# A change to a kernel

A Trainium2 kernel in raw Bass. Each change is traced through the code before it is run; then its result is given, and at the end why.

## The inputs

The reference program's inputs, by name, type and shape:

~~~text
x: float32 [128, 64, 128]
ctx_1024: float32 [128, 64, 128]
L0_attn_Wq: float32 [128, 128]
L0_attn_Wk: float32 [128, 128]
L0_attn_Wv: float32 [128, 128]
L0_attn_Wo: float32 [128, 128]
L0_attn_omega: float32 [128, 64]
L0_attn_W1: float32 [128, 512]
L0_attn_b1: float32 [512]
L0_attn_W2: float32 [512, 128]
L0_attn_b2: float32 [128]
L0_attn_gamma: float32 [128]
L0_attn_beta: float32 [128]
L0_xattn_Wq: float32 [128, 128]
L0_xattn_Wk: float32 [128, 128]
L0_xattn_Wv: float32 [128, 128]
L0_ffn_wf: float32 [128, 128]
L0_ffn_uf: float32 [128, 128]
L0_ffn_bf: float32 [128]
L0_ffn_wi: float32 [128, 128]
L0_ffn_ui: float32 [128, 128]
L0_ffn_bi: float32 [128]
L0_ffn_wc: float32 [128, 128]
L0_ffn_uc: float32 [128, 128]
L0_ffn_bc: float32 [128]
L0_ffn_wo: float32 [128, 128]
L0_ffn_uo: float32 [128, 128]
L0_ffn_bo: float32 [128]
L0_ffn_in_c: float32 [128]
~~~

## The kernel

This version passes the check below. Parts that the changes do not touch are left out, as marked.

~~~python
from contextlib import ExitStack
import numpy as np
import concourse.bass as bass
from concourse import mybir
F32 = mybir.dt.float32
F32R = mybir.dt.float32r
ALU = mybir.AluOpType
ACT = mybir.ActivationFunctionType
AX = mybir.AxisListType
P = 128
SEQS, SEQ, D = 128, 64, 128
TOKENS = SEQS * SEQ
T = 2
BT = T * P
NB = TOKENS // BT
STEPS = BT // SEQ
HEADS, DH, M = 2, 64, 128
FC = 4
VW = D + 1
GT = 4
GV = 1
NG = TOKENS // (GT * P)
FEAT_EPS = 1e-6
LN_EPS = 1e-5
ATTN_LN_EPS = 1e6
GAMMA, THETA, SCALE_BASE = 0.96875, 10000.0, 512.0
W_COLS = [("aq_T", D), ("ak_T", D), ("av_T", D), ("ao", D), ("omega_T", M), ("aq", D), ("ak", D),
          ("w1", FC * P), ("w2", FC * P), ("b1", FC), ("gamma", 1), ("beta", 1), ("b2", D),
          ("rq", D), ("rk", D), ("rv", D), ("wf", D), ("wi", D), ("wc", D),
          ("uf", D), ("ui", D), ("uc", D), ("wo", D), ("uo", D), ("c0", 1), ("gate_b", 3)]
FRONT_COLS = 7 * D
C_COLS = [("ident", P), ("causal", P), ("decay", P), ("q_cos", SEQ), ("q_sin", SEQ),
          ("k_cos", SEQ), ("k_sin", SEQ)]
def offsets(cols):
    at, where = 0, {}
    for name, n in cols:
        where[name] = (at, at + n)
        at += n
    return where, at
def program(nc, x_rows, x_cols, ctx_cols, weights, out_bias, consts, out):
    wat, wn = offsets(W_COLS)
    cat, cn = offsets(C_COLS)
    LAST = NB + 3
    LOOP0 = 4
    U = 4
    LOOP1 = LOOP0 + (NB - LOOP0) // U * U
    AHEAD1 = LOOP0 + (NB - 1 - LOOP0) // U * U
    def live(b):
        return not isinstance(b, int) or 0 <= b < NB
    def last_mlp(i):
        return isinstance(i, int) and i == NB
    def last_retention(i):
        return isinstance(i, int) and i == NB + 1
    def last_recurrence(i):
        return isinstance(i, int) and i == NB + 2
    def nth(b, per, k):
        return b * per + k
    with ExitStack() as ctx:
        def sb(name, shape, dt=F32):
            return ctx.enter_context(nc.sbuf_tensor(name, shape, dt))
        def sem(name):
            return ctx.enter_context(nc.semaphore(name))
# ... lines 63 to 77 left out
        def w(name):
            return wts[:, wat[name][0]:wat[name][1]]
        def s(name, of):
            return of[:, split_at[name][0]:split_at[name][1]]
        def c(name):
            return con[:, cat[name][0]:cat[name][1]]
        ident = c("ident")
        def front_qk(of, h):
            return s("front", of)[:, 0:4 * P].rearrange("p (j h m) -> p j h m", j=2, h=HEADS)[:, :, h, :]
        def pairs(ap):
            return ap.rearrange("p (n two) -> p n two", two=2)
        def turned(table):
            return c(table).unsqueeze(1).broadcast_to([P, STEPS, SEQ])
# ... lines 91 to 96 left out
        ctxT = sb("ctxT", [P, BT])
        ctx_hi = sb("ctx_hi", [P, BT], F32R)
        ctx_lo = sb("ctx_lo", [P, BT], F32R)
# ... lines 100 to 140 left out
        gain = sb("gain", [P, SEQ])
        x2_all = sb("x2_all", [P, TOKENS])
        x2T_all = sb("x2T_all", [P, TOKENS])
        state2 = sb("state2", [P, 2, SEQ])
        add_hi = sb("add_hi", [P, D], F32R)
        add_lo = sb("add_lo", [P, D], F32R)
        ident_r = sb("ident_r", [P, P], F32R)
        e_h = sb("e_h", [P, 2, GT * D])
        e_st = sb("e_st", [P, 4, GT, 6])
        e_mv = sb("e_mv", [P, 4, GT, 2])
        e_ve = sb("e_ve", [P, 4, GT])
        e_rs = sb("e_rs", [P, 4, GT])
        e_nb = sb("e_nb", [P, 4, GT])
        GATE = ctx.enter_context(nc.psum_tensor("gate_banks", [P, 1024], F32))
        bank = [None, None] + [ctx.enter_context(nc.psum_tensor(f"bank{n}", [P, 512], F32)) for n in range(2, 5)]
        pair = ctx.enter_context(nc.psum_tensor("banks56", [P, 2, 512], F32))
        bank += [pair[:, 0, :], pair[:, 1, :], ctx.enter_context(nc.psum_tensor("bank7", [P, 512], F32))]
        Z = [bank[2], bank[4]]
        VQ = [bank[3], bank[5]]
        NORM_T, Q, HID, FEAT_T = bank[6], bank[3], [bank[6], bank[7]], [bank[2], bank[4]]
        RSC, Y, ASC, ROUT, K, V = bank[5], bank[3], bank[6], bank[7], bank[2], bank[4]
        NUM, X1_T, X2_T = [bank[5], bank[6]], bank[3], bank[7]
        BETA = bank[7]
        OUT_Z = bank[3:7]
        front_in, con_in, w_in, bo_in, xT_in, xa_in, xb_in, ctx_in = (sem(n) for n in (
            "front_in", "con_in", "w_in", "bo_in", "xT_in", "xa_in", "xb_in", "ctx_in"))
# ... lines 167 to 170 left out
        (proj_mm, gatex_mm, step_mm, norm_T, q_mm, hid_mm, feat_T, rsc_mm, y_mm, asc_mm,
         rout_mm, k_mm, v_mm, num_mm, x1_T, x2_T) = (sem(n) for n in (
             "proj_mm", "gatex_mm", "step_mm", "norm_T", "q_mm", "hid_mm", "feat_T",
             "rsc_mm", "y_mm", "asc_mm", "rout_mm", "k_mm", "v_mm", "num_mm", "x1_T", "x2_T"))
        (xhi_a, chi_a, sq_a, val_a, exp_a, nhi_a, hid_a, featT_a, v_a, x1T_a, x1hi_a, x2T_a,
         tanh_a, k_a, gbias_a) = (sem(n) for n in (
             "xhi_a", "chi_a", "sq_a", "val_a", "exp_a", "nhi_a", "hid_a", "featT_a", "v_a", "x1T_a",
             "x1hi_a", "x2T_a", "tanh_a", "k_a", "gbias_a"))
        (top_v, max_v, bias_v, parts_v, state_v, un_v, qmul_v, rw_v, s1_v, aw_v, s2_v, x1_v,
         den_v, rden_v, u0_v, u_v, x2_v, nlo_v) = (sem(n) for n in (
             "top_v", "max_v", "bias_v", "parts_v", "state_v", "un_v", "qmul_v", "rw_v",
             "s1_v", "aw_v", "s2_v", "x1_v", "den_v", "rden_v", "u0_v", "u_v", "x2_v",
             "nlo_v"))
        st_v = [sem(f"st{n}_v") for n in range(3)]
        mv_v = [sem(f"mv{n}_v") for n in range(3)]
        ve_p = [sem(f"ve{n}_p") for n in range(3)]
        rs_p = [sem(f"rs{n}_p") for n in range(3)]
        q_p, kmul_p, k_p, xb_p, keep_p, xlo_p, clo_p, x1lo_p, x2lo_p = (sem(n) for n in (
            "q_p", "kmul_p", "k_p", "xb_p", "keep_p", "xlo_p", "clo_p", "x1lo_p", "x2lo_p"))
        (f_st2, f_add_mm, f_hi, f_lo, f_z, f_tanh, f_s, f_sp, f_st, f_mv, f_ve, f_rs, f_nb, f_o, f_oa) = (
            sem(n) for n in ("f_st2", "f_add_mm", "f_hi", "f_lo", "f_z", "f_tanh", "f_s", "f_sp",
                             "f_st", "f_mv", "f_ve", "f_rs", "f_nb", "f_o", "f_oa"))
        stored = [sem("f_out0"), sem("f_out1")]
        def group(of, g, t0=0, t1=GT):
            return of[:, bass.ds(g * (GT * D) + t0 * D, (t1 - t0) * D)]
        block = ctx.enter_context(nc.Block())
        @block.sync
        def _(sp):
            sp.dma_start(wts[:, 0:FRONT_COLS], weights[:, 0:FRONT_COLS]).then_inc(front_in, 16)
            def step(j):
                if live(j):
                    b = j
                    if live(b - 1):
                        sp.wait_ge(xlo_p, nth(b - 1, 1, 1))
                    sp.dma_start(xT[:], x_cols[bass.ds(b, 1), :, :].rearrange("o p n -> (o p) n")
                                 ).then_inc(xT_in, 16)
                if live(j - 1):
                    b = j - 1
                    if live(b - 1):
                        sp.wait_ge(u_v, nth(b - 1, 1, 1))
                    sp.dma_start(x_attn[:].rearrange("p t d -> p (t d)"),
                                 x_rows[bass.ds(b, 1), :, :].rearrange("o p n -> (o p) n")
                                 ).then_inc(xa_in, 16)
                if live(j - 2):
                    b = j - 2
                    if live(b - 1):
                        sp.wait_ge(xb_p, nth(b - 1, 1, 1))
                    sp.dma_start(x_mlp[:].rearrange("p t d -> p (t d)"),
                                 x_rows[bass.ds(b, 1), :, :].rearrange("o p n -> (o p) n")
                                 ).then_inc(xb_in, 16)
                    if live(b - 1):
                        sp.wait_ge(v_mm, nth(b - 1, 1, 1))
                    sp.dma_start(ctxT[:], ctx_cols[bass.ds(b, 1), :, :].rearrange("o p n -> (o p) n")
                                 ).then_inc(ctx_in, 16)
            step(0)
            sp.dma_start(con[:], consts).then_inc(con_in, 16)
            sp.dma_start(wts[:, FRONT_COLS:], weights[:, FRONT_COLS:]).then_inc(w_in, 16)
            sp.dma_start(bo_row[:], out_bias).then_inc(bo_in, 16)
            for j in range(1, LOOP0):
                step(j)
            with sp.Fori(LOOP0, NB) as j:
                step(j)
            for j in range(NB, NB + 2):
                step(j)
            def store(g, odd):
                sp.wait_ge(f_o, g + 1)
                sp.wait_ge(f_oa, g + 1)
                sp.dma_start(out[bass.ds(g, 1), :, :].rearrange("o p n -> (o p) n"),
                             group(x2_all, g)).then_inc(stored[odd], 16)
            with sp.Fori(0, NG - 1, 2) as g:
                store(g, 0)
                store(g + 1, 1)
            for odd in range(2):
                sp.wait_ge(stored[odd], 16 * (NG // 2))
        @block.tensor
        def _(pe):
            pe.wait_ge(front_in, 16)
            for h in range(HEADS):
                r = slice(DH * h, DH * h + DH)
                pe.matmul(bank[2 + h][:, 0:P], w("aq_T")[r, :], w("omega_T")[r, :], start=True, stop=True)
                pe.matmul(bank[2 + h][:, P:2 * P], w("ak_T")[r, :], w("omega_T")[r, :], start=True, stop=True)
                pe.matmul(bank[2 + h][:, 2 * P:3 * P], w("av_T")[r, :], w("ao")[r, :],
                          start=True, stop=True).then_inc(prep_mm, 1)
            pe.wait_ge(front_hi, 1)
            pe.wait_ge(front_lo, 1)
            def three(dst, lhs_lo, lhs_hi, rhs_lo, rhs_hi, start=True):
                pe.matmul(dst, lhs_lo, rhs_hi, start=start, stop=False, skip_group_check=not start)
                pe.matmul(dst, lhs_hi, rhs_lo, start=False, stop=False, skip_group_check=not start)
                return pe.matmul(dst, lhs_hi, rhs_hi, start=False, stop=True, skip_group_check=not start)
            def front(b, t):
                if t == 0:
                    pe.wait_ge(xhi_a, nth(b, 1, 1))
                    pe.wait_ge(xlo_p, nth(b, 1, 1))
                if live(b - 2) and t == 0:
                    pe.wait_ge(k_a, nth(b - 2, 1, 1))
                if live(b - 2) and t == 1:
                    pe.wait_ge(v_a, nth(b - 2, 1, 1))
                r = slice(t * P, (t + 1) * P)
                w_lo, w_hi = s("front", sw_lo), s("front", sw_hi)
                three(Z[t][:], x_lo[:, r], x_hi[:, r], w_lo[:, 0:512], w_hi[:, 0:512])
            def front_rest(b, t):
# ... lines 272 to 276 left out
                w_lo, w_hi = s("front", sw_lo), s("front", sw_hi)
                pe.matmul(VQ[t][:], x_lo[:, r], w_hi[:, 512:1024], start=True, stop=False)
                pe.matmul(VQ[t][:], x_hi[:, r], w_lo[:, 512:1024], start=False, stop=False)
                if live(b - 1) and t == 1:
                    pe.wait_ge(un_v, nth(b - 1, 1, 1))
                    turn(NORM_T, u_n, norm_T)
                pe.matmul(VQ[t][:], x_hi[:, r], w_hi[:, 512:1024], start=False, stop=True).then_inc(proj_mm, 1)
            def gates_x(b):
                pe.wait_ge(gbias_a, nth(b, 1, 1))
                pe.wait_ge(x2T_a, nth(b, 1, 1))
                for part, moving in ((sw_lo, x2_hi), (sw_hi, x2_lo), (sw_hi, x2_hi)):
                    if moving is x2_lo:
                        pe.wait_ge(x2lo_p, nth(b, 1, 1))
                    for g in range(3):
                        pe.matmul(GATE[:, g * BT:(g + 1) * BT], s("gate_w", part)[:, g * D:(g + 1) * D], moving[:],
                                  start=False, stop=(part is sw_hi and moving is x2_hi), skip_group_check=True)
            def step(b, k):
                if not (isinstance(b, int) and b == 0 and k == 0):
                    pe.wait_ge(state_v, nth(b, STEPS, k))
                for g in range(3):
                    at = g * BT + k * SEQ
                    mm = pe.matmul(GATE[:, at:at + SEQ], gate_u[:, g, :], state[:],
                                   start=False, stop=True, skip_group_check=True)
                mm.then_inc(step_mm, 1)
            def turn(dst, src, done):
                for t in range(T):
                    mm = pe.transpose(dst[:, t * P:(t + 1) * P], src[:, t, :], ident)
                mm.then_inc(done, 1)
            def turn_features(b, t):
                pe.wait_ge(exp_a, nth(b, T, t + 1))
                for j in range(4):
                    mm = pe.transpose(FEAT_T[t][:, j * P:(j + 1) * P], feat[:, t, j * M:(j + 1) * M], ident)
                mm.then_inc(feat_T, 1)
            def queries(i):
                pe.wait_ge(x1lo_p, nth(i - 2, 1, 1))
                if live(i):
                    pe.wait_ge(sq_a, nth(i, T, 1))
                    pe.wait_ge(val_a, nth(i, T, 1))
                three(Q[:, 0:BT], s("rq", sw_lo), s("rq", sw_hi), x1_lo[:], x1_hi[:])
                three(Q[:, BT:2 * BT], s("rq_rot", sw_lo), s("rq_rot", sw_hi), x1_lo[:],
                      x1_hi[:]).then_inc(q_mm, 1)
            def tokens_part(g):
                if g >= 4:
                    pe.wait_ge(f_tanh, g - 3)
                for t in range(GT):
                    pe.matmul(OUT_Z[g % 4][:, t * D:(t + 1) * D], x2T_all[:, (g * GT + t) * P:(g * GT + t + 1) * P],
                              w("wo"), start=(t == 0), stop=False, skip_group_check=True)
            def mlp_second(b, half):
                pe.wait_ge(hid_a, nth(b, FC, 2 * half + 2))
                for f in (2 * half, 2 * half + 1):
                    for t in range(T):
                        mm = pe.matmul(Y[:, t * P:(t + 1) * P], hidden[:, f, t * P:(t + 1) * P],
                                       w("w2")[:, f * P:(f + 1) * P], start=(f == 0 and t == 0),
                                       stop=(f == FC - 1), skip_group_check=True)
                if half == 1:
                    mm.then_inc(y_mm, 1)
            def retention_scores(i):
                pe.wait_ge(q_p, nth(i - 2, 1, 1))
                pe.wait_ge(k_p, nth(i - 2, 1, 1))
                if live(i):
                    pe.wait_ge(sq_a, nth(i, T, 2))
                    pe.wait_ge(val_a, nth(i, T, 2))
                for t in range(T):
                    r = slice(t * P, (t + 1) * P)
                    mm = pe.matmul(RSC[:, r], kT[:, r], qT[:, r], start=True, stop=True)
                mm.then_inc(rsc_mm, 1)
            def retention_output(i):
                pe.wait_ge(rw_v, nth(i - 2, 1, 1))
                pe.wait_ge(v_a, nth(i - 2, 1, 1))
                for t in range(T):
                    mm = pe.matmul(ROUT[:, t * P:(t + 1) * P], ret_w[:, t, :], rv[:, t, :],
                                   start=True, stop=True)
                mm.then_inc(rout_mm, 1)
            def body(i):
# ... lines 351 to 433 left out
                if live(i - 1):
                    if isinstance(i, int) and i == 1:
                        pe.wait_ge(late_hi, 1)
                        pe.wait_ge(late_lo, 1)
                    pe.wait_ge(chi_a, nth(i - 1, 1, 1))
                    pe.wait_ge(clo_p, nth(i - 1, 1, 1))
                    three(K[:, 0:BT], s("rk", sw_lo), s("rk", sw_hi), ctx_lo[:], ctx_hi[:])
                    three(K[:, BT:2 * BT], s("rk_rot", sw_lo), s("rk_rot", sw_hi), ctx_lo[:],
                          ctx_hi[:]).then_inc(k_mm, 1)
                    for t in range(T):
                        mm = pe.matmul(V[:, t * P:(t + 1) * P], ctxT[:, t * P:(t + 1) * P], w("rv"),
# ... lines 445 to 471 left out
            def state_part(g):
                for part in (add_lo, add_hi):
                    mm = pe.matmul(OUT_Z[g % 4][:].rearrange("p (t d) -> p t d", t=GT), ident_r[:],
                                   part[:].unsqueeze(1).broadcast_to([P, GT, D]),
                                   start=False, stop=(part is add_hi), skip_group_check=True)
                mm.then_inc(f_z, 1)
# ... lines 478 to 480 left out
            pe.matmul(bank[2][:, 0:D], state2[:].rearrange("p a b -> p (a b)"), out_u[:],
                      start=False, stop=True).then_inc(f_add_mm, 1)
            tokens_part(3)
            pe.wait_ge(f_hi, 1)
# ... lines 485 to 491 left out
        def _(act):
            def front_parts():
                fw = s("front", sw_hi)
                act.wait_ge(front_in, 16)
                act.activation(fw[:, 6 * P:8 * P], wts[:, wat["aq"][0]:wat["ak"][1]], ACT.Copy)
                for h in range(HEADS):
                    act.wait_ge(prep_mm, h + 1)
                    act.activation(front_qk(sw_hi, h), bank[2 + h][:, 0:2 * P].rearrange("p (j m) -> p j m", j=2),
                                   ACT.Copy, scale=float(DH) ** -0.25)
                    ins = act.activation(fw[:, (4 + h) * P:(5 + h) * P], bank[2 + h][:, 2 * P:3 * P], ACT.Copy)
                    ins.then_inc(front_hi, 1)
            def late_parts():
                act.wait_ge(w_in, 16)
                act.activation(s("w1", sw_hi), w("w1"), ACT.Copy, scale=w("gamma")).then_inc(w1_hi, 1)
                for name in ("rk", "rq"):
                    act.activation(s(name, sw_hi), w(name), ACT.Copy)
                    src, dst = pairs(w(name)), pairs(s(name + "_rot", sw_hi))
                    act.activation(dst[:, :, 0], src[:, :, 1], ACT.Copy, scale=-1.0)
                    act.activation(dst[:, :, 1], src[:, :, 0], ACT.Copy)
                act.activation(s("gate_w", sw_hi)[:, 0:2 * D], wts[:, wat["wf"][0]:wat["wi"][1]], ACT.Copy, scale=0.5)
                act.activation(s("gate_w", sw_hi)[:, 2 * D:3 * D], w("wc"), ACT.Copy).then_inc(late_hi, 1)
            def squares(b, t):
                act.wait_ge(proj_mm, nth(b, T, t + 1))
                act.activation(qk_sq[:, t, :], VQ[t][:, 2 * P:4 * P], ACT.Square).then_inc(sq_a, 1)
                if live(b - 1):
                    act.wait_ge(num_mm, nth(b - 1, T, t + 1))
                act.activation(values[:, t, :, 0:D], VQ[t][:, 0:2 * P].rearrange("p (h d) -> p h d", h=HEADS),
                               ACT.Copy).then_inc(val_a, 1)
            def features(b, t, js=range(4)):
                if 0 in js:
                    act.wait_ge(bias_v, nth(b, T, t + 1))
                for j in js:
                    ins = act.activation(feat[:, t, j * M:(j + 1) * M], Z[t][:, j * P:(j + 1) * P], ACT.Exp,
                                         bias=z_bias[:, t, j:j + 1])
                if 3 in js:
                    ins.then_inc(exp_a, 1)
            def tanh(b, k):
                act.wait_ge(step_mm, nth(b, STEPS, k + 1))
                view = GATE[:, 0:3 * BT].rearrange("p (g n) -> p g n", g=3)
                act.activation(gates[:], view[:, :, k * SEQ:(k + 1) * SEQ], ACT.Tanh).then_inc(tanh_a, 1)
            def gate_biases(b):
                if live(b - 1):
                    act.wait_ge(tanh_a, nth(b - 1, STEPS, STEPS))
                act.activation(GATE[:, 0:3 * BT].rearrange("p (g n) -> p g n", g=3),
                               gate_b[:].unsqueeze(2).broadcast_to([P, 3, BT]), ACT.Copy).then_inc(gbias_a, 1)
            def x_part(b):
                act.wait_ge(xT_in, nth(b, 16, 16))
                if live(b - 1):
                    act.wait_ge(proj_mm, nth(b - 1, T, T))
                act.activation(x_hi[:], xT[:], ACT.Copy).then_inc(xhi_a, 1)
            def relu(b, f):
                if isinstance(b, int) and b == 0:
                    act.wait_ge(w1_lo, 1)
                act.wait_ge(hid_mm, nth(b, 2, f // 2 + 1))
                act.activation(hidden[:, f, :], HID[f // 2][:, (f % 2) * BT:(f % 2 + 1) * BT], ACT.Relu,
                               bias=b1[:, f:f + 1]).then_inc(hid_a, 1)
            def body(i):
                if isinstance(i, int) and i == 0:
                    x_part(0)
                    front_parts()
                if live(i):
# ... lines 553 to 560 left out
                if live(i):
                    features(i, 0, (2, 3))
                    squares(i, 1)
                if live(i - 1):
                    relu(i - 1, 0)
                    relu(i - 1, 1)
                if live(i):
                    features(i, 1)
                if live(i - 1):
                    relu(i - 1, 2)
                    relu(i - 1, 3)
                if live(i - 3):
                    tanh(i - 3, 1)
                if live(i):
                    for t in range(T):
                        act.wait_ge(feat_T, nth(i, T, t + 1))
                        act.activation(featT[:, t, :], FEAT_T[t][:], ACT.Copy, bias=FEAT_EPS,
                                       scale=float(M) ** -0.5).then_inc(featT_a, 1)
                if not (isinstance(i, int) and not live(i + 1)):
                    x_part(i + 1)
                if isinstance(i, int) and i == 0:
                    late_parts()
                if live(i - 1):
                    act.wait_ge(ctx_in, nth(i - 1, 16, 16))
                    if live(i - 2):
                        act.wait_ge(k_mm, nth(i - 2, 1, 1))
                    act.activation(ctx_hi[:], ctxT[:], ACT.Copy).then_inc(chi_a, 1)
                if live(i - 3):
                    tanh(i - 3, 2)
                if live(i - 1):
                    act.wait_ge(k_mm, nth(i - 1, 1, 1))
                    if live(i - 2):
                        act.wait_ge(kmul_p, nth(i - 2, 1, 1))
                    act.activation(k_two[:], K[:], ACT.Copy).then_inc(k_a, 1)
                    act.wait_ge(v_mm, nth(i - 1, 1, 1))
                    act.activation(rv[:].rearrange("p t d -> p (t d)"), V[:, 0:BT], ACT.Copy).then_inc(v_a, 1)
                    if last_mlp(i):
                        tanh(i - 3, 3)
                    act.wait_ge(x1_T, nth(i - 1, 1, 1))
                    act.activation(x1T[:], X1_T[:, 0:BT], ACT.Copy).then_inc(x1T_a, 1)
                    act.activation(x1_hi[:], X1_T[:, 0:BT], ACT.Copy).then_inc(x1hi_a, 1)
                if live(i - 3) and not last_mlp(i):
                    tanh(i - 3, 3)
                if live(i - 2):
                    act.wait_ge(x2_T, nth(i - 2, 1, 1))
                    act.activation(x2_hi[:], X2_T[:, 0:BT], ACT.Copy)
                    act.activation(x2T_all[:, bass.ds((i - 2) * BT, BT)], X2_T[:, 0:BT], ACT.Copy).then_inc(x2T_a, 1)
                if isinstance(i, int) and i == 2:
                    act.wait_ge(gates_marked, 1)
                if isinstance(i, int) and i == 2:
                    act.wait_ge(late_lo, 1)
                if live(i - 2):
                    gate_biases(i - 2)
            for i in range(LOOP0):
                body(i)
            with act.Fori(LOOP0, AHEAD1 - U + 1, U) as i:
                for n in range(U):
                    body(i + n)
            for i in range(AHEAD1, LAST):
                body(i)
            def last(g, n, scaled):
                act.wait_ge(f_z, g + 1)
                if scaled:
                    act.wait_ge(f_nb, g - 2)
                if scaled or g >= 2:
                    act.wait_ge(f_s, g - 1)
                    act.wait_ge(f_sp, g - 1)
                act.activation(e_h[:, n % 2, :], OUT_Z[n][:], ACT.Tanh).then_inc(f_tanh, 1)
                if scaled:
                    scale(g - 3, (n - 3) % 4)
            def scale(g, n):
                for t in range(GV, GT):
                    ins = act.activation(group(x2_all, g, t, t + 1), group(x2_all, g, t, t + 1), ACT.Identity,
                                         bias=e_nb[:, n, t:t + 1], scale=e_rs[:, n, t:t + 1])
                ins.then_inc(f_oa, 1)
            for g in range(4):
                last(g, g, g >= 3)
            with act.Fori(4, NG - 3, 4) as g:
                for n in range(4):
                    last(g + n, n, True)
            for g in range(NG - 3, NG):
                act.wait_ge(f_nb, g + 1)
                scale(g, g % 4)
        @block.vector
        def _(dve):
            for t in range(T):
                nc.vector.memset(values[:, t, :, D:VW], 1.0)
            dve.memset(ones_row[:], 1.0)
            dve.memset(minus_half[:], -0.5)
            dve.memset(ln_eps[:, 0, :], ATTN_LN_EPS)
            dve.memset(ln_eps[:, 1, :], LN_EPS)
            def less_hi(name, r, src, scale):
                dst = s(name, sw_lo)[:, r]
                return dve.scalar_tensor_tensor(dst, src, scale, s(name, sw_hi)[:, r].bitcast(F32),
                                                ALU.mult, ALU.subtract)
            def front_parts():
                for h in range(HEADS):
                    dve.wait_ge(front_hi, h + 1)
                    if h == 0:
                        less_hi("front", slice(6 * P, 8 * P), wts[:, wat["aq"][0]:wat["ak"][1]], 1.0)
                    dve.scalar_tensor_tensor(front_qk(sw_lo, h),
                                             bank[2 + h][:, 0:2 * P].rearrange("p (j m) -> p j m", j=2),
                                             float(DH) ** -0.25, front_qk(sw_hi, h).bitcast(F32),
                                             ALU.mult, ALU.subtract)
                    ins = dve.tensor_tensor(s("front", sw_lo)[:, (4 + h) * P:(5 + h) * P], bank[2 + h][:, 2 * P:3 * P],
                                            s("front", sw_hi)[:, (4 + h) * P:(5 + h) * P].bitcast(F32), ALU.subtract)
                ins.then_inc(front_lo, 1)
            def first_layer_parts():
                dve.wait_ge(beta_mm, 1)
                dve.tensor_tensor(b1[:], BETA[:, 0:FC], w("b1"), ALU.add)
                dve.wait_ge(w1_hi, 1)
                dve.scalar_tensor_tensor(s("w1", sw_lo), w("w1"), w("gamma"), s("w1", sw_hi).bitcast(F32),
                                         ALU.mult, ALU.subtract).then_inc(w1_lo, 1)
            def late_parts():
                dve.memset(state[:], 2.0).then_inc(state_2, 1)
                dve.tensor_scalar(gate_b[:, 0:2], w("gate_b")[:, 0:2], 0.5, None, ALU.mult)
                dve.tensor_copy(gate_b[:, 2:3], w("gate_b")[:, 2:3])
                dve.wait_ge(late_hi, 1)
                for name in ("rk", "rq"):
                    less_hi(name, slice(0, D), w(name), 1.0)
                    src, hi, lo = pairs(w(name)), pairs(s(name + "_rot", sw_hi)), pairs(s(name + "_rot", sw_lo))
                    for n, scale in ((0, -1.0), (1, 1.0)):
                        dve.scalar_tensor_tensor(lo[:, :, n], src[:, :, 1 - n], scale, hi[:, :, n].bitcast(F32),
                                                 ALU.mult, ALU.subtract)
                dve.wait_ge(state_2, 1)
                dve.tensor_scalar(state[:], state[:], w("c0"), None, ALU.mult).then_inc(state_0, 1)
                less_hi("gate_w", slice(0, 2 * D), wts[:, wat["wf"][0]:wat["wi"][1]], 0.5)
                less_hi("gate_w", slice(2 * D, 3 * D), w("wc"), 1.0).then_inc(late_lo, 1)
            front_parts()
            half_scale2 = -0.5 * float(DH) ** -0.5
            def z_tops(b, t):
                dve.wait_ge(proj_mm, nth(b, T, t + 1))
                dve.tensor_reduce(z_top[:, t, :], Z[t][:].rearrange("p (j m) -> p j m", j=4), AX.X, ALU.max)
                dve.wait_ge(sq_a, nth(b, T, t + 1))
                dve.tensor_reduce(sq_sum[:, t, :], qk_sq[:, t, :].rearrange("p (j d) -> p j d", j=4), AX.X,
                                  ALU.add).then_inc(top_v, 1)
            def z_maxima(b, t):
                dve.wait_ge(top_v, nth(b, T, t + 1))
                dve.scalar_tensor_tensor(z_max[:, t, :], sq_sum[:, t, :], half_scale2, z_top[:, t, :],
                                         ALU.mult, ALU.add).then_inc(max_v, 1)
            def z_biases(b, t):
                dve.wait_ge(max_v, nth(b, T, t + 1))
                dve.scalar_tensor_tensor(z_bias[:, t, :], sq_sum[:, t, :], half_scale2, z_max[:, t, :],
                                         ALU.mult, ALU.subtract).then_inc(bias_v, 1)
            def cell_keep(b, k):
                dve.wait_ge(tanh_a, nth(b, STEPS, k + 1))
                dve.scalar_tensor_tensor(keep[:], gates[:, 0, :], 1.0, state[:], ALU.add, ALU.mult)
            def cell_gain(b, k):
                dve.scalar_tensor_tensor(gain[:], gates[:, 1, :], 1.0, gates[:, 2, :], ALU.add,
                                         ALU.mult).then_inc(parts_v, 1)
            def cell_state(b, k):
                dve.wait_ge(parts_v, nth(b, STEPS, k + 1))
                dve.scalar_tensor_tensor(state[:], keep[:], 0.5, gain[:], ALU.mult, ALU.add).then_inc(state_v, 1)
            def row_stats(n, src, b):
                for t in range(T):
                    ins = dve.bn_stats(st[n][:, t, :], src[:, t, :])
                ins.then_inc(st_v[n], 1)
            def mean_var(n, b):
                if isinstance(b, int):
                    dve.wait_ge(st_v[n], nth(b, 1, 1))
                for t in range(T):
                    ins = dve.bn_aggr(mv[n][:, t, :], st[n][:, t, :])
                ins.then_inc(mv_v[n], 1)
            def normalise(n, dst, src, b, t, done):
                if t == 0:
                    dve.wait_ge(rs_p[n], nth(b, 1, 1))
                ins = dve.tensor_scalar(dst[:, t, :], src[:, t, :], mv[n][:, t, 0:1], rstd[n][:, t:t + 1],
                                        ALU.subtract, ALU.mult)
                if t == T - 1:
                    ins.then_inc(done, 1)
            three_dims = "p (s n) -> p s n"
            def decayed(b):
                dve.wait_ge(rsc_mm, nth(b, 1, 1))
                dve.tensor_tensor(ret_w[:], RSC[:, 0:BT].rearrange("p (t n) -> p t n", t=T),
                                  c("decay").unsqueeze(1).broadcast_to([P, T, P]), ALU.mult).then_inc(rw_v, 1)
            def retained(b):
                dve.wait_ge(rout_mm, nth(b, 1, 1))
                dve.tensor_tensor(s2[:].rearrange("p t d -> p (t d)"), ROUT[:, 0:BT],
                                  x1[:].rearrange("p t d -> p (t d)"), ALU.add).then_inc(s2_v, 1)
                dve.wait_ge(s2_v, nth(b, 1, 1))
                row_stats(2, s2, b)
            def turn_queries(b, twin):
                if twin == 0:
                    dve.wait_ge(q_mm, nth(b, 1, 1))
                dst, table = ((q_c, "q_cos"), (q_s, "q_sin"))[twin]
                return dve.tensor_tensor(dst[:].rearrange(three_dims, s=STEPS),
                                         Q[:, twin * BT:(twin + 1) * BT].rearrange(three_dims, s=STEPS),
                                         turned(table), ALU.mult)
            def body(i):
# ... lines 750 to 767 left out
                if live(i - 1):
                    dve.wait_ge(nhi_a, nth(i - 1, 1, 1))
                    dve.tensor_tensor(n_lo[:], NORM_T[:, 0:BT], n_hi[:].bitcast(F32), ALU.subtract).then_inc(nlo_v, 1)
                if live(i):
                    z_tops(i, 1)
# ... lines 773 to 793 left out
                if live(i - 1):
                    dve.wait_ge(y_mm, nth(i - 1, 1, 1))
                    dve.wait_ge(xb_p, nth(i - 1, 1, 1))
                    dve.tensor_tensor(s1[:].rearrange("p t d -> p (t d)"), Y[:, 0:BT],
                                      x_mlp_b[:].rearrange("p t d -> p (t d)"), ALU.add).then_inc(s1_v, 1)
                    dve.wait_ge(s1_v, nth(i - 1, 1, 1))
                    row_stats(1, s1, i - 1)
# ... lines 801 to 812 left out
                if live(i - 2) and not last_retention(i):
# ... lines 814 to 816 left out
                    dve.tensor_tensor(s2[:].rearrange("p t d -> p (t d)"), ROUT[:, 0:BT],
                                      x1[:].rearrange("p t d -> p (t d)"), ALU.add).then_inc(s2_v, 1)
                if live(i - 1) and not last_mlp(i):
                    mean_var(1, i - 1)
# ... lines 821 to 842 left out
                if live(i):
                    dve.wait_ge(xa_in, nth(i, 16, 16))
                    dve.wait_ge(num_mm, nth(i, T, T))
                    sums = pair[:, :, 0:HEADS * VW].rearrange("p t (h n) -> p t h n", h=HEADS)[:, :, :, D]
                    dve.tensor_scalar(den[:], sums, FEAT_EPS, None, ALU.add).then_inc(den_v, 1)
                    dve.wait_ge(den_v, nth(i, 1, 1))
                    dve.reciprocal(rden[:], den[:]).then_inc(rden_v, 1)
                    dve.wait_ge(rden_v, nth(i, 1, 1))
                    for t in range(T):
                        dve.scalar_tensor_tensor(u[:, t, :], NUM[t][:, 0:D], rden[:, t, 0:1], x_attn[:, t, :],
                                                 ALU.mult, ALU.add).then_inc(u0_v, 1)
                    for t in range(T):
                        dve.wait_ge(u0_v, nth(i, T, t + 1))
                        ins = dve.scalar_tensor_tensor(u[:, t, :], NUM[t][:, VW:VW + D], rden[:, t, 1:2], u[:, t, :],
                                                       ALU.mult, ALU.add)
                    ins.then_inc(u_v, 1)
                    dve.wait_ge(u_v, nth(i, 1, 1))
                    row_stats(0, u, i)
# ... lines 861 to 871 left out
            with dve.Fori(LOOP0, LOOP1 - U + 1, U) as i:
                for n in range(U):
                    body(i + n)
            for i in range(LOOP1, LAST):
                body(i)
            dve.wait_ge(state_v, STEPS * NB)
            for n in range(2):
                dve.tensor_copy(state2[:, n, :], state[:]).then_inc(f_st2, 1)
            dve.tensor_copy(ident_r[:], ident)
            dve.wait_ge(f_add_mm, 1)
            dve.tensor_copy(add_hi[:], bank[2][:, 0:D]).then_inc(f_hi, 1)
            dve.wait_ge(f_hi, 1)
            dve.tensor_tensor(add_lo[:], bank[2][:, 0:D], add_hi[:].bitcast(F32), ALU.subtract).then_inc(f_lo, 1)
            dve.wait_ge(keep_p, NB)
            def residual(g, odd, stats_too):
                dve.wait_ge(f_tanh, g + 1)
                if stats_too:
                    dve.wait_ge(f_st, g)
                dve.tensor_tensor(group(x2_all, g, 0, GT - 1), group(x2_all, g, 0, GT - 1),
                                  e_h[:, odd, 0:(GT - 1) * D], ALU.add).then_inc(f_s, 1)
            def moments(g, n):
                for t in range(GT):
                    ins = dve.bn_aggr(e_mv[:, n, t, :], e_st[:, n, t, :])
                ins.then_inc(f_mv, 1)
            def scale_bias(g, n):
                dve.wait_ge(f_rs, g + 1)
                dve.scalar_tensor_tensor(e_nb[:, n, :], e_mv[:, n, :, 0], -1.0, e_rs[:, n, :],
                                         ALU.mult, ALU.mult).then_inc(f_nb, 1)
            def scaled(g, n):
                for t in range(GV):
                    ins = dve.tensor_scalar(group(x2_all, g, t, t + 1), group(x2_all, g, t, t + 1),
                                            e_mv[:, n, t, 0:1], e_rs[:, n, t:t + 1], ALU.subtract, ALU.mult)
                ins.then_inc(f_o, 1)
            def summed(g, n):
                for t in range(GT):
                    ins = dve.bn_stats(e_st[:, n, t, :], group(x2_all, g, t, t + 1))
                ins.then_inc(f_st, 1)
            def stage(g, n):
                loop = not isinstance(g, int)
                residual(g, n % 2, loop or g > 0)
                if loop or g >= 1:
                    moments(g - 1, (n - 1) % 4)
                dve.wait_ge(f_s, g + 1)
                dve.wait_ge(f_sp, g + 1)
                if loop or g >= 2:
                    scale_bias(g - 2, (n - 2) % 4)
                summed(g, n)
                if loop or g >= 2:
                    scaled(g - 2, (n - 2) % 4)
            for g in range(4):
                stage(g, g)
            with dve.Fori(4, NG - 3, 4) as g:
                for n in range(4):
                    stage(g + n, n)
            dve.wait_ge(f_st, NG)
            moments(NG - 1, 3)
            scale_bias(NG - 2, 2)
            scaled(NG - 2, 2)
            scale_bias(NG - 1, 3)
            scaled(NG - 1, 3)
        @block.gpsimd
        def _(pool):
            def halves():
                pool.wait_ge(con_in, 16)
                pool.wait_ge(w_in, 16)
                for g, un_ in enumerate(("uf", "ui", "uc")):
                    half = 0.5 if g < 2 else 1.0
                    pool.tensor_scalar(gate_u[:, g, :], w(un_), 0.5 * half, 1.0, ALU.mult, ALU.mult)
                pool.tensor_scalar(out_u[:], w("uo"), 0.5, 1.0, ALU.mult, ALU.mult).then_inc(prep_pool, 1)
                pool.wait_ge(front_lo, 1)
            def root(n, b):
                pool.wait_ge(mv_v[n], nth(b, 1, 1))
                pool.tensor_tensor(ve[n][:], mv[n][:, :, 1], ln_eps[:, min(n, 1), 0:T], ALU.add).then_inc(ve_p[n], 1)
                pool.wait_ge(ve_p[n], nth(b, 1, 1))
                pool.tensor_tensor(rstd[n][:], ve[n][:], minus_half[:, 0:T], ALU.pow).then_inc(rs_p[n], 1)
            def x_part(b):
                pool.wait_ge(xhi_a, nth(b, 1, 1))
                pool.tensor_tensor(x_lo[:], xT[:], x_hi[:].bitcast(F32), ALU.subtract).then_inc(xlo_p, 1)
            def keys(b):
                pool.wait_ge(k_a, nth(b, 1, 1))
                three_dims = "p (s n) -> p s n"
                pool.tensor_tensor(k_c[:].rearrange(three_dims, s=STEPS), k_two[:, 0:BT].rearrange(three_dims, s=STEPS),
                                   turned("k_cos"), ALU.mult)
                pool.tensor_tensor(k_s[:].rearrange(three_dims, s=STEPS),
                                   k_two[:, BT:2 * BT].rearrange(three_dims, s=STEPS),
                                   turned("k_sin"), ALU.mult).then_inc(kmul_p, 1)
                pool.wait_ge(kmul_p, nth(b, 1, 1))
                pool.tensor_tensor(kT[:], k_c[:], k_s[:], ALU.add).then_inc(k_p, 1)
            def keep_rows(b):
                pool.wait_ge(x2_v, nth(b, 1, 1))
                pool.tensor_copy(x2_all[:, bass.ds(b * BT, BT)],
                                 x2[:].rearrange("p t d -> p (t d)")).then_inc(keep_p, 1)
            def body(i):
                if isinstance(i, int) and i == 0:
                    x_part(0)
                    halves()
                if live(i - 2):
                    keys(i - 2)
                if live(i - 1):
                    b = i - 1
                    pool.wait_ge(xb_in, nth(b, 16, 16))
                    if live(b - 1):
                        pool.wait_ge(s1_v, nth(b - 1, 1, 1))
                    pool.tensor_tensor(x_mlp_b[:], x_mlp[:], w("b2").unsqueeze(1).broadcast_to([P, T, D]),
                                       ALU.add).then_inc(xb_p, 1)
                if live(i - 2):
                    pool.wait_ge(qmul_v, nth(i - 2, 1, 1))
                    pool.tensor_tensor(qT[:], q_c[:], q_s[:], ALU.add).then_inc(q_p, 1)
                if last_retention(i):
                    keep_rows(i - 3)
                if not (isinstance(i, int) and not live(i + 1)):
                    x_part(i + 1)
                if live(i - 1):
                    pool.wait_ge(chi_a, nth(i - 1, 1, 1))
                    pool.tensor_tensor(ctx_lo[:], ctxT[:], ctx_hi[:].bitcast(F32), ALU.subtract).then_inc(clo_p, 1)
                    root(1, i - 1)
                if live(i - 2):
                    root(2, i - 2)
                if live(i - 1):
                    pool.wait_ge(x1hi_a, nth(i - 1, 1, 1))
                    pool.tensor_tensor(x1_lo[:], x1T[:], x1_hi[:].bitcast(F32), ALU.subtract).then_inc(x1lo_p, 1)
                if live(i - 2):
                    pool.wait_ge(x2T_a, nth(i - 2, 1, 1))
                    pool.tensor_tensor(x2_lo[:], x2T_all[:, bass.ds((i - 2) * BT, BT)], x2_hi[:].bitcast(F32),
                                       ALU.subtract).then_inc(x2lo_p, 1)
                if live(i):
                    root(0, i)
                if live(i - 2) and not last_mlp(i):
                    keep_rows(i - 2)
            for i in range(LOOP0):
                body(i)
            with pool.Fori(LOOP0, AHEAD1 - U + 1, U) as i:
                for n in range(U):
                    body(i + n)
            for i in range(AHEAD1, LAST):
                body(i)
            def residual(g, odd):
                pool.wait_ge(f_tanh, g + 1)
                pool.tensor_tensor(group(x2_all, g, GT - 1, GT), group(x2_all, g, GT - 1, GT),
                                   e_h[:, odd, (GT - 1) * D:GT * D], ALU.add).then_inc(f_sp, 1)
            def rooted(g, n):
                pool.wait_ge(f_mv, g + 1)
                pool.tensor_tensor(e_ve[:, n, :], e_mv[:, n, :, 1], ln_eps[:, 1, :], ALU.add).then_inc(f_ve, 1)
                pool.wait_ge(f_ve, g + 1)
                pool.tensor_tensor(e_rs[:, n, :], e_ve[:, n, :], minus_half[:], ALU.pow).then_inc(f_rs, 1)
            pool.wait_ge(keep_p, NB)
            residual(0, 0)
            for g in range(1, 5):
                residual(g, g % 2)
                rooted(g - 1, g - 1)
            with pool.Fori(5, NG - 3, 4) as g:
                for n in range(4):
                    residual(g + n, (n + 1) % 2)
                    rooted(g + (n - 1), n)
            for g in range(NG - 3, NG):
                residual(g, g % 2)
                rooted(g - 1, (g - 1) % 4)
            rooted(NG - 1, 3)
def tables():
    f = np.float32
    pos = np.arange(SEQ, dtype=f)
    half = D // 2
    vec = (np.arange(0, D, 2, dtype=f) + f(0.4 * D)) / f(1.4 * D)
    scale = vec[None, :] ** (pos / f(SCALE_BASE))[:, None]
    freqs = f(1.0) / f(THETA) ** (np.arange(half, dtype=f) / f(half))
    angle = pos[:, None] * freqs[None, :]
    up = lambda a: np.repeat(a, 2, axis=-1).T.astype(f)
    sin, cos = np.sin(angle), np.cos(angle)
    inv = f(1.0) / scale
    r = np.arange(P)
    same = (r[:, None] // SEQ) == (r[None, :] // SEQ)
    later = same & (r[None, :] >= r[:, None])
    diff = (r[None, :] - r[:, None]).astype(f)
    return {"ident": np.eye(P), "causal": later, "decay": np.where(later, f(GAMMA) ** np.where(later, diff, 0), 0),
            "q_cos": up(cos * scale), "q_sin": up(sin * scale), "k_cos": up(cos * inv), "k_sin": up(sin * inv)}
def kernel(**inputs):
    import concourse.bacc as _bacc
# ... lines 1049 to 1053 left out
    pack = {
# ... lines 1055 to 1058 left out
        "beta": a["L0_attn_beta"][:, None], "b2": np.tile(a["L0_attn_b2"][None, :], (P, 1)),
        "rq": a["L0_xattn_Wq"], "rk": a["L0_xattn_Wk"], "rv": a["L0_xattn_Wv"],
        "wf": a["L0_ffn_wf"].T, "wi": a["L0_ffn_wi"].T, "wc": a["L0_ffn_wc"].T,
        "uf": a["L0_ffn_uf"].T, "ui": a["L0_ffn_ui"].T, "uc": a["L0_ffn_uc"].T,
        "wo": a["L0_ffn_wo"].T, "uo": a["L0_ffn_uo"].T, "c0": a["L0_ffn_in_c"][:, None],
        "gate_b": np.stack([a["L0_ffn_bf"], a["L0_ffn_bi"], a["L0_ffn_bc"]], axis=1),
    }
# ... lines 1066 to 1072 left out
    arrays = {k: np.ascontiguousarray(v) for k, v in arrays.items()}
    nc = _bacc.Bacc("TRN2", target_bir_lowering=False, num_devices=1)
    args = [nc.dram_tensor(k, v.shape, F32, kind="ExternalInput").ap() for k, v in arrays.items()]
    out = nc.dram_tensor("out", (NG, P, GT * D), F32, kind="ExternalOutput").ap()
    program(nc, *args, out)
    r = _run(nc, [arrays], core_ids=[0])
    got = r.results[0]["out"]
    return got.reshape(NG, P, GT, D).transpose(0, 2, 1, 3).reshape(SEQS, SEQ, D)
~~~

## The check

Each version is built for the chip and then run in the instruction-level simulator with its race detector on. The run must end, and the outputs must be finite and agree with the reference within bounds. A version can fail by a data race, a semaphore race, a deadlock, NaN or inf, wrong values, a read of memory that it has not written, or a refusal by the build. The simulator fills memory that was never written with NaN and refuses most reads of bytes that still belong to an earlier tile.

## Change 1, to the kernel above

~~~diff
--- before.py
+++ after.py
@@ -18,7 +18,8 @@
 FC = 4
 VW = D + 1
 GT = 4
-GV = 1
+GV = (1, 0)
+RV = GT * D * 5 // 8
 NG = TOKENS // (GT * P)
 FEAT_EPS = 1e-6
 LN_EPS = 1e-5
@@ -191,8 +192,10 @@
             sem(n) for n in ("f_st2", "f_add_mm", "f_hi", "f_lo", "f_z", "f_tanh", "f_s", "f_sp",
                              "f_st", "f_mv", "f_ve", "f_rs", "f_nb", "f_o", "f_oa"))
         stored = [sem("f_out0"), sem("f_out1")]
+        def columns_of(of, g, c0, c1):
+            return of[:, bass.ds(g * (GT * D) + c0, c1 - c0)]
         def group(of, g, t0=0, t1=GT):
-            return of[:, bass.ds(g * (GT * D) + t0 * D, (t1 - t0) * D)]
+            return columns_of(of, g, t0 * D, t1 * D)
         block = ctx.enter_context(nc.Block())
         @block.sync
         def _(sp):
@@ -233,8 +236,9 @@
             for j in range(NB, NB + 2):
                 step(j)
             def store(g, odd):
-                sp.wait_ge(f_o, g + 1)
                 sp.wait_ge(f_oa, g + 1)
+                if GV[odd]:
+                    sp.wait_ge(f_o, g + 1)
                 sp.dma_start(out[bass.ds(g, 1), :, :].rearrange("o p n -> (o p) n"),
                              group(x2_all, g)).then_inc(stored[odd], 16)
             with sp.Fori(0, NG - 1, 2) as g:
@@ -576,15 +580,15 @@
                         act.wait_ge(feat_T, nth(i, T, t + 1))
                         act.activation(featT[:, t, :], FEAT_T[t][:], ACT.Copy, bias=FEAT_EPS,
                                        scale=float(M) ** -0.5).then_inc(featT_a, 1)
+                if live(i - 1):
+                    act.wait_ge(ctx_in, nth(i - 1, 16, 16))
+                    if live(i - 2):
+                        act.wait_ge(k_mm, nth(i - 2, 1, 1))
+                    act.activation(ctx_hi[:], ctxT[:], ACT.Copy).then_inc(chi_a, 1)
                 if not (isinstance(i, int) and not live(i + 1)):
                     x_part(i + 1)
                 if isinstance(i, int) and i == 0:
                     late_parts()
-                if live(i - 1):
-                    act.wait_ge(ctx_in, nth(i - 1, 16, 16))
-                    if live(i - 2):
-                        act.wait_ge(k_mm, nth(i - 2, 1, 1))
-                    act.activation(ctx_hi[:], ctxT[:], ACT.Copy).then_inc(chi_a, 1)
                 if live(i - 3):
                     tanh(i - 3, 2)
                 if live(i - 1):
@@ -621,24 +625,24 @@
             def last(g, n, scaled):
                 act.wait_ge(f_z, g + 1)
                 if scaled:
-                    act.wait_ge(f_nb, g - 2)
+                    act.wait_ge(f_nb, g - 3)
                 if scaled or g >= 2:
                     act.wait_ge(f_s, g - 1)
                     act.wait_ge(f_sp, g - 1)
                 act.activation(e_h[:, n % 2, :], OUT_Z[n][:], ACT.Tanh).then_inc(f_tanh, 1)
                 if scaled:
-                    scale(g - 3, (n - 3) % 4)
+                    scale(g - 4, n)
             def scale(g, n):
-                for t in range(GV, GT):
+                for t in range(GV[n % 2], GT):
                     ins = act.activation(group(x2_all, g, t, t + 1), group(x2_all, g, t, t + 1), ACT.Identity,
                                          bias=e_nb[:, n, t:t + 1], scale=e_rs[:, n, t:t + 1])
                 ins.then_inc(f_oa, 1)
             for g in range(4):
-                last(g, g, g >= 3)
+                last(g, g, False)
             with act.Fori(4, NG - 3, 4) as g:
                 for n in range(4):
                     last(g + n, n, True)
-            for g in range(NG - 3, NG):
+            for g in range(NG - 4, NG):
                 act.wait_ge(f_nb, g + 1)
                 scale(g, g % 4)
         @block.vector
@@ -887,8 +891,8 @@
                 dve.wait_ge(f_tanh, g + 1)
                 if stats_too:
                     dve.wait_ge(f_st, g)
-                dve.tensor_tensor(group(x2_all, g, 0, GT - 1), group(x2_all, g, 0, GT - 1),
-                                  e_h[:, odd, 0:(GT - 1) * D], ALU.add).then_inc(f_s, 1)
+                dve.tensor_tensor(columns_of(x2_all, g, 0, RV), columns_of(x2_all, g, 0, RV),
+                                  e_h[:, odd, 0:RV], ALU.add).then_inc(f_s, 1)
             def moments(g, n):
                 for t in range(GT):
                     ins = dve.bn_aggr(e_mv[:, n, t, :], e_st[:, n, t, :])
@@ -898,10 +902,11 @@
                 dve.scalar_tensor_tensor(e_nb[:, n, :], e_mv[:, n, :, 0], -1.0, e_rs[:, n, :],
                                          ALU.mult, ALU.mult).then_inc(f_nb, 1)
             def scaled(g, n):
-                for t in range(GV):
+                for t in range(GV[n % 2]):
                     ins = dve.tensor_scalar(group(x2_all, g, t, t + 1), group(x2_all, g, t, t + 1),
                                             e_mv[:, n, t, 0:1], e_rs[:, n, t:t + 1], ALU.subtract, ALU.mult)
-                ins.then_inc(f_o, 1)
+                    if t == GV[n % 2] - 1:
+                        ins.then_inc(f_o, 2)
             def summed(g, n):
                 for t in range(GT):
                     ins = dve.bn_stats(e_st[:, n, t, :], group(x2_all, g, t, t + 1))
@@ -979,11 +984,12 @@
                     pool.tensor_tensor(qT[:], q_c[:], q_s[:], ALU.add).then_inc(q_p, 1)
                 if last_retention(i):
                     keep_rows(i - 3)
+                if live(i - 1):
+                    pool.wait_ge(chi_a, nth(i - 1, 1, 1))
+                    pool.tensor_tensor(ctx_lo[:], ctxT[:], ctx_hi[:].bitcast(F32), ALU.subtract).then_inc(clo_p, 1)
                 if not (isinstance(i, int) and not live(i + 1)):
                     x_part(i + 1)
                 if live(i - 1):
-                    pool.wait_ge(chi_a, nth(i - 1, 1, 1))
-                    pool.tensor_tensor(ctx_lo[:], ctxT[:], ctx_hi[:].bitcast(F32), ALU.subtract).then_inc(clo_p, 1)
                     root(1, i - 1)
                 if live(i - 2):
                     root(2, i - 2)
@@ -1007,8 +1013,8 @@
                 body(i)
             def residual(g, odd):
                 pool.wait_ge(f_tanh, g + 1)
-                pool.tensor_tensor(group(x2_all, g, GT - 1, GT), group(x2_all, g, GT - 1, GT),
-                                   e_h[:, odd, (GT - 1) * D:GT * D], ALU.add).then_inc(f_sp, 1)
+                pool.tensor_tensor(columns_of(x2_all, g, RV, GT * D), columns_of(x2_all, g, RV, GT * D),
+                                   e_h[:, odd, RV:GT * D], ALU.add).then_inc(f_sp, 1)
             def rooted(g, n):
                 pool.wait_ge(f_mv, g + 1)
                 pool.tensor_tensor(e_ve[:, n, :], e_mv[:, n, :, 1], ln_eps[:, 1, :], ALU.add).then_inc(f_ve, 1)
~~~

### Trace

**Step 1. The hunks, in order.**
- `GV = (1, 0)` is indexed by group parity, and `RV = 512*5//8 = 320` columns.
- `columns_of` is a new helper, and `group` is rewritten over it.
- `store`: the `f_oa` wait comes first, and the `f_o` wait is kept only for even groups.
- ACT `body`: the `ctx_hi` block (`ctx_in`, `k_mm`, `chi_a`) moves ahead of `x_part(i + 1)`.
- `last`: it waits for `f_nb` at g-3 and calls `scale(g - 4, n)`. The prologue never scales, and the tail covers 4 groups.
- ACT `scale`: tiles `GV[n % 2]` to 3 of `x2_all`, slots n of `e_nb` and `e_rs`.
- DVE `residual`: columns 0 to 320 of `x2_all` and `e_h`.
- DVE `scaled`: even groups only, with `f_o` rising by 2.
- Pool `body`: the `ctx_lo` block moves ahead of `x_part(i + 1)`.
- Pool `residual`: columns 320 to 512.

**Step 2. Helper and counts.** `group` gives start g*512 + t0*128 and length (t1-t0)*128, as before. NG = 8192/512 = 16. The ACT loop `Fori(4, 13, 4)` takes g = 4, 8, 12, so `last` covers 4 to 15 and scales 0 to 11. The tail scales 12 to 15. That is 16 `f_oa` increments, one per group.

**Step 3. Do the `f_o` values fit the waits?** Group 0 brings `f_o` to 2, group 2 to 4, group 14 to 16. `store(0)` waits for 1, `store(2)` for 3 (2 is too little, 4 meets it), and `store(14)` for 15. Slot (n-2)%4 has the group's parity. For odd groups `range(0)` leaves `ins` unused, because the increment sits inside the loop. The architecture summary in the Trainium skill speaks of compute semaphores by 1. Whether a builder check rejects a step of 2 is not shown, so a small doubt stays here.

**Step 4. The column split.** Tile 2 (256 to 384) is now shared: DVE adds 256 to 320, Pool adds 320 to 384. Does `bn_stats` see both? `stage` has `dve.wait_ge(f_s, g + 1)` and `dve.wait_ge(f_sp, g + 1)` before `summed`. The two `e_h` ranges meet at 320 without overlap. The next tanh into that `e_h` half waits for both `f_s` and `f_sp` at g-1, where g-2 is the previous user. The operands are fp32 in SBUF on engines that may access it.

**Step 5. The moved context blocks.** `ctx_hi` for i-1 needs `ctx_in` from SP `step(i + 1)`, whose transfers wait for `xlo_p` of i, `u_v` of i-1, `xb_p` of i-2 and `v_mm` of i-2. None needs `x_part(i + 1)`. ACT and Pool both take context first and x second, so `chi_a` then `xhi_a` are produced in the order Pool consumes them. Pool's overwrite of `ctx_lo` still follows `k_mm` of i-2 through `chi_a`. At i = 0 no context block exists, and at i = NB only that block does. No cycle appears in the printed lines; parts of `body` are left out.

**Step 6. Does ACT scale a group too soon?** `scale(g - 4)` follows `act.wait_ge(f_nb, g - 3)`, exactly the increment of `scale_bias(g - 4)`. That DVE instruction comes after `summed(g - 4)`, whose `f_st` was awaited by the following `residual`. So ACT's in-place write of `x2_all`, tile 0 of odd groups included, follows the statistics reads. In even groups DVE holds tile 0 and ACT tiles 1 to 3, which are disjoint. The store of an odd group needs only `f_oa`.

**Step 7. Are the four slots of `e_rs` and `e_nb` still enough?** `scale(g - 4, n)` reads the very slot that group g will fill. Middle trip, g = 8: ACT runs tanh(8), scale(4) on slot 0, then tanh(9), bringing `f_tanh` to 10. DVE `residual(9)` waits for `f_tanh` 10, then `moments(8)` brings `f_mv` to 9, and Pool `rooted(8, 0)` waits for 9 before writing `e_rs[:, 0]`. ScalarE's queue is strict FIFO as the Trainium skill's PSUM page has it, and scale(4) sits before tanh(9). The old kernel leans on the same tanh signal for slot reuse. FIFO issue alone is not a stated completion guarantee, but a path through tanh(9) at least exists. Slot n of `e_nb` is rewritten later still, in stage g+2.

**Step 8. The last trip, g = 15.** ACT runs `last(15, 3, True)`: tanh(15) brings `f_tanh` to 16, then `scale(11, 3)` reads `e_nb[:, 3, t]` and `e_rs[:, 3, t]` for t = 0 to 3. There is no tanh(16) behind it. What must the overwriters await?
- DVE stage 15 waits for `f_tanh` 16, which tanh(15) alone meets, plus `f_st`, `f_s`, `f_sp` and `f_rs` values supplied by DVE and Pool.
- DVE then does `dve.wait_ge(f_st, NG)` and `moments(NG - 1, 3)`, bringing `f_mv` to 16.
- Pool `rooted(NG - 1, 3)` waits for `f_mv` 16 and its own `f_ve` 16, then writes `e_rs[:, 3, :]`.
- DVE `scale_bias(NG - 1, 3)` waits for `f_rs` 16 and writes `e_nb[:, 3, :]`.

Neither chain contains an increment made at or after `scale(11)`. `f_oa` is awaited only by SP, and neither DVE nor Pool waits for SP in this phase.

**Step 9. Was this ordered before?** The old `last(15)` scaled group 12 on slot 0, which nobody rewrites. Group 11 was scaled in `last(14)`, ahead of tanh(15), so `f_tanh` 16 covered it. Moving the scale one group later removes that cover at the end.

**Step 10. Could timing hide it?** `scale(11)` is four activations with two pointer operands each. The overwriters first run a residual, `bn_stats`, `bn_aggr` and two Pool operations. The read may well finish first, so the values might be right in a run. The order is nonetheless missing, and a race detector looks for exactly that.

**Step 11. Weighing.** The tail accesses to `e_rs[:, 3]` (ACT read, Pool write) and `e_nb[:, 3]` (ACT read, DVE write) have no ordering wait on any schedule. Pool's write is met first. The step of 2 on `f_o` is a minor build doubt. No deadlock or missing data shows up elsewhere. The forecast is a data race in the final group's slot reuse.

Verdict before the run: it fails with a data race (chance of passing: 12 in 100).

### Result

The version failed with a data race.

~~~text
RaceCondition: Single-core race (core 0)
WRITE(e_rs) without proper synchronization with prior op READ(e_rs) which is Activation instruction #1093, but this WRITE is only synchronized with Activation instructions through #1092.
Prior Instruction I-2416 : ACT Activation out=[dt.float32@x2_all_set:R[Activation_tmp_2414][[8192, 128], [1, 128]]] in=[dt.float32@x2_all_set:R[Activation_tmp_2414][[8192, 128], [1, 128]], dt.float32@e_nb_set+12:[[16, 128], [1, 1]], dt.float32@e_rs_set+12:[[16, 128], [1, 1]], 0] func=ActivationFunctionType.Identity 
Current Instruction I-4153 :  PL TensorTensor wait:S[f_ve]>=16 out=[dt.float32@e_rs_set+12:[[16, 128], [1, 4]]] in=[dt.float32@e_ve_set+12:[[16, 128], [1, 4]], dt.float32@minus_half_set:[[4, 128], [1, 4]]] op=AluOpType.pow  update:S[f_rs]++1
~~~

## Trying a fix

Step 8 found it: Activation #1093 is the first read of `scale(11, 3)`, #1092 is tanh(15), and the Pool `pow` I-4153 overwrites `e_rs` slot 3 (`+12`). The last `rooted` needs a wait for `f_oa` 12; `f_rs` 16 then carries that order to the `e_nb` write too.

~~~diff
--- before.py
+++ after.py
@@ -1033,4 +1033,5 @@
                 residual(g, g % 2)
                 rooted(g - 1, (g - 1) % 4)
+            pool.wait_ge(f_oa, NG - 4)
             rooted(NG - 1, 3)
 def tables():
~~~

The twelfth `f_oa` increment comes from the last activation of `scale(11, 3)`, so Pool's write follows all four reads. DVE waits for `f_rs` 16 before writing `e_nb`, so it is covered through Pool. `scale(11)` needs only `f_nb` 12, raised in stage 13, so no cycle forms. All `f_oa` increments come from ACT in order. Earlier slot reuses have a following tanh. The remaining risk is a second fault among left-out lines of `body`. Chance of passing: 92 in 100.

The patched version passed the check.

The run confirms that `pool.wait_ge(f_oa, NG - 4)` removes the reported race and that no other fault shows in the simulator; the patched version was not run on a chip. It cures the fault. It gives up the overlap of the last `rooted` with `scale(11, 3)`, including its `e_ve` addition, so the wait could stand just before the `pow`. "needs only `f_nb` 12" is false: `last(15, 3, True)` also waits for `f_z` 16, `f_s` 14 and `f_sp` 14, none held by the new wait.

## Why change 1 failed

The deciding rule, from the code and the message: a slot's rewriter on another engine must be ordered after the slot's last compute read, by a wait of its own or through a chain of waits on other engines, and that order must start from the last reader's own increment, from a later compute instruction's on that engine, or from one on or behind a drain there. Before the change, `last(14)` scaled group 11 ahead of the next tanh, which covered the slot. The Trainium skill's architecture page calls unsynchronised access a real hazard. Whether a chip would reach the overlap is not run; the chain before the write is long.

The trace in hindsight. The forecast was right. Step 8 decided it and holds, and the message shows the `e_rs` pair it named. Step 9 correctly names what protected the slot in the first kernel.

Step 3's doubt about `then_inc(f_o, 2)` is settled for the build and the simulator, because the patched version keeps it; a chip is not run. Step 8's `e_nb` race does not appear in the message; in the patched version the same Pool wait orders that pair through `f_rs`. Step 5 rested partly on left-out lines of `body`; the pass supports it for the simulator. Step 10 is a timing estimate, not run.

To carry over. When a read of a rotating slot is moved one stage later on its engine, find the signal that frees the slot and check the last trip, where the later instruction that used to carry the signal may not exist.
